# Compressed interaction network with a three-layer head over 32 embedded fields

A Trainium2 kernel in raw Bass, and a series of changes to it. Each change is traced through the code, then its result is given.

The kernel runs 1024 rows in eight tiles of 128. The pool queue gathers 32 embeddings per row into `emb`, the tensor engine transposes them into `stage`, the scalar engine copies them to `x0t`, and the sync queue stores them twice to a DRAM scratch, from which it loads shifted copies into `rolled` and unshifted ones into `xk_sb`. Each tile has six phases, two column halves times three layers: the vector and pool engines form products in `zd` and `zg` (three slots each), the tensor engine contracts them into `acc`, and the scalar engine applies Relu. The first tile, a loop over tiles 1 to 5 and the last two tiles share one body per queue, and the dense head of a tile runs inside the next one (the last tile's at the end). Inside the tiles every cross-queue order is a semaphore count written as a function of the tile; gathers run two tiles ahead and transposes one.

## The inputs

The reference program's inputs, by name, type and shape:

~~~text
dense_ctx: float32 [1024, 16]
ids: int32 [1024, 32]
tbl_0: float32 [1250, 16]
tbl_1: float32 [1000, 16]
tbl_2: float32 [1000, 16]
tbl_3: float32 [1000, 16]
tbl_4: float32 [125000, 16]
tbl_5: float32 [1250, 16]
tbl_6: float32 [12500, 16]
tbl_7: float32 [1000, 16]
tbl_8: float32 [1000, 16]
tbl_9: float32 [12500, 16]
tbl_10: float32 [1000, 16]
tbl_11: float32 [12500, 16]
tbl_12: float32 [12500, 16]
tbl_13: float32 [12500, 16]
tbl_14: float32 [1000, 16]
tbl_15: float32 [1250, 16]
tbl_16: float32 [1000, 16]
tbl_17: float32 [125000, 16]
tbl_18: float32 [1250, 16]
tbl_19: float32 [1000, 16]
tbl_20: float32 [12500, 16]
tbl_21: float32 [12500, 16]
tbl_22: float32 [12500, 16]
tbl_23: float32 [1250, 16]
tbl_24: float32 [125000, 16]
tbl_25: float32 [1000, 16]
tbl_26: float32 [125000, 16]
tbl_27: float32 [1000, 16]
tbl_28: float32 [12500, 16]
tbl_29: float32 [125000, 16]
tbl_30: float32 [1250, 16]
tbl_31: float32 [1000, 16]
W_top1: float32 [208, 512]
b_top1: float32 [512]
W_top2: float32 [512, 256]
b_top2: float32 [256]
W_top3: float32 [256, 1]
L0_rec_W0: float32 [32, 32, 64]
L0_rec_W1: float32 [32, 64, 64]
L0_rec_W2: float32 [32, 64, 64]
~~~

## The kernel

This version passes the check below.

~~~python
from contextlib import ExitStack
import numpy as np
import concourse.bass as bass
from concourse import mybir
F32 = mybir.dt.float32
I32 = mybir.dt.int32
U32 = mybir.dt.uint32
ALU = mybir.AluOpType
ACT = mybir.ActivationFunctionType
AX_X = mybir.AxisListType.X
P = 128
FIELDS = 32
DIM = 16
BATCH = 1024
MAPS = 64
TB = 128
TILES = BATCH // TB
HALF = 512
STREAM = 2 * HALF
COLS = TB * DIM
NCH = FIELDS * MAPS // P
BASES = [0, 4, 8, 12, 13, 1, 2, 3, 5, 6, 7, 9, 10, 11, 14, 15]
L0CH = 5
H1, H2 = 512, 256
DENSE = 16
ZD_ROWS = MAPS + DENSE
PHASES = [(0, 0), (1, 0), (0, 1), (1, 1), (0, 2), (1, 2)]
POOL_CHUNKS = [0, 0, 4, 2, 4, 2]
POOL_CHUNKS_FIRST = [0, 0, 0, 2, 4, 2]
ZD_BUFS = 3
ZG_BUFS = 3
GATHERS_AFTER = [9, 1, 1, 1, 5, 1, 14]
DMA_RING = 8192
class Plan:
    def __init__(self, pool_chunks, like=None):
        self.phases = []
        nd = ng = 0
        for p, (_, layer) in enumerate(PHASES):
            n = L0CH if layer == 0 else NCH
            first_pool = n - pool_chunks[p]
            dve = [("dve", nd + i, j, min(2, first_pool - j)) for i, j in enumerate(range(0, first_pool, 2))]
            pool = [("pool", ng + i, j, 1) for i, j in enumerate(range(first_pool, n))]
            order, taken = [], 0
            for i, item in enumerate(dve):
                order.append(item)
                while taken < len(pool) and (taken + 1) * len(dve) <= (i + 1) * (len(pool) + 1):
                    order.append(pool[taken])
                    taken += 1
            self.phases.append((dve, pool, order + pool[taken:]))
            nd += len(dve)
            ng += len(pool)
        self.total = {"dve": nd, "pool": ng}
        self.steady = self.total if like is None else like.total
        self.end = {who: [sum(len(x[k]) for x in self.phases[:p + 1]) for p in range(6)]
                    for k, who in enumerate(("dve", "pool"))}
    def slot(self, who, n):
        bufs = ZD_BUFS if who == "dve" else ZG_BUFS
        return (n + self.steady[who] - self.total[who]) % bufs
STEADY = Plan(POOL_CHUNKS)
FIRST = Plan(POOL_CHUNKS_FIRST, like=STEADY)
def is_first(t):
    return isinstance(t, int) and t == 0
def plan_of(t):
    return FIRST if is_first(t) else STEADY
def count(who, t, n):
    if is_first(t):
        return n
    return STEADY.total[who] * t + (FIRST.total[who] - STEADY.total[who] + n)
def freed_at(who, t, n):
    plan = plan_of(t)
    slot = plan.slot(who, n)
    before = [x for x in range(n) if plan.slot(who, x) == slot]
    if before:
        return count(who, t, before[-1] + 1)
    if is_first(t):
        return None
    last = max(x for x in range(STEADY.total[who]) if STEADY.slot(who, x) == slot)
    return count(who, t, last + 1 - STEADY.total[who])
def build_cin_tower(nc, ids, dense_t, tables, w0a, w0b, w0c, w12, wtop1, btop1, wtop2, btop2, wtop3,
                    eye, eye2, out):
    with ExitStack() as ctx:
        def sb(name, shape, dt=F32):
            return ctx.enter_context(nc.sbuf_tensor(name, shape, dt))
        def psum(name, shape):
            return ctx.enter_context(nc.psum_tensor(name, shape, F32))
        def sem(name):
            return ctx.enter_context(nc.semaphore(name))
        rolled = sb("rolled", [P, NCH, COLS])
        zd = sb("zd", [P, ZD_BUFS, 2, STREAM])
        zg = sb("zg", [P, ZG_BUFS, STREAM])
        xk_sb = sb("xk_sb", [P, 2, STREAM])
        relu_ab = sb("relu_ab", [P, 2, HALF])
        x0t = sb("x0t", [P, FIELDS * DIM // P, TB])
        emb = sb("emb", [P, FIELDS * DIM])
        ids_sb = sb("ids_sb", [P, TILES, FIELDS], I32)
        ids_tile = sb("ids_tile", [P, FIELDS], I32)
        w0 = sb("w0", [P, L0CH, MAPS])
        w0rev = sb("w0rev", [P, L0CH - 1, MAPS])
        w12_sb = sb("w12_sb", [P, 2, NCH, MAPS])
        wt1a = sb("wt1a", [P, H1])
        wt1b = sb("wt1b", [ZD_ROWS, H1])
        wt2 = sb("wt2", [P, H1 // P, H2])
        wt3 = sb("wt3", [P, H2 // P])
        bt1 = sb("bt1", [P, H1 // P])
        bt2 = sb("bt2", [P, H2 // P])
        eye_sb = sb("eye_sb", [P, P])
        eye2_sb = sb("eye2_sb", [P, MAPS])
        zpart = sb("zpart", [P, 3, 2, TB])
        z01 = sb("z01", [P, TB])
        z2d = sb("z2d", [ZD_ROWS, TB])
        h1 = sb("h1", [P, H1 // P, TB])
        h2 = sb("h2", [P, H2 // P, TB])
        y_sb = sb("y_sb", [1, TB])
        acc = psum("acc", [P, 2, HALF])
        xk_ps = psum("xk_ps", [P, 2, STREAM])
        stage = psum("stage", [P, FIELDS * DIM // P, TB])
        mlp = psum("mlp", [P, HALF])
        scratch = nc.dram_tensor("x0_scratch", [2, FIELDS, DIM, TB], F32, kind="Internal").ap()
        out_row = out.rearrange("b o -> o b")
        const_in = sem("const_in")
        const_count = 16 * 17
        w0_zeroed = sem("w0_zeroed")
        w0_ready = sem("w0_ready")
        ids_in = sem("ids_in")
        ids_copied = sem("ids_copied")
        gathered = sem("gathered")
        transposed = sem("transposed")
        x0t_ready = sem("x0t_ready")
        base_in = [sem("base_x_in"), sem("base_y_in")]
        base_ps = sem("base_ps")
        scratch_in = sem("scratch_in")
        rolled_in = [[sem(f"rolled_{'xy'[s]}{j}_in") for j in range(NCH)] for s in range(2)]
        zd_ready = sem("zd_ready")
        zd_used = sem("zd_used")
        zg_ready = sem("zg_ready")
        zg_used = sem("zg_used")
        xk_ps_ready = sem("xk_ps_ready")
        xk_sb_ready = sem("xk_sb_ready")
        relu_ready = sem("relu_ready")
        reduced = sem("reduced")
        dense_in = sem("dense_in")
        zsum_done = sem("zsum_done")
        zsum_sb = sem("zsum_sb")
        h1_done = sem("h1_done")
        h1_sb = sem("h1_sb")
        h2_done = sem("h2_done")
        h2_sb = sem("h2_sb")
        y_done = sem("y_done")
        y_ready = sem("y_ready")
        out_done = sem("out_done")
        block = ctx.enter_context(nc.Block())
        def twice(x, w):
            return bass.AP(x.tensor, x.offset, [x.ap[0], [0, w], x.ap[-1]])
        @block.sync
        def _(sp):
            def known(value):
                return value if isinstance(value, int) else sp.snap(sp.to_reg(value))
            def at(t):
                return t * TB if isinstance(t, int) else sp.snap(t * TB)
            def load_dense(first):
                sp.dma_start(z2d[MAPS:ZD_ROWS, :], dense_t[:, bass.ds(first, TB)]).then_inc(dense_in, 16)
            def store_y(m):
                first = at(m)
                sp.wait_ge(y_ready, m + 1)
                sp.dma_start(out_row[:, bass.ds(first, TB)], y_sb[:, :]).then_inc(out_done, 16)
            def store_scratch(tiles):
                sp.wait_ge(x0t_ready, tiles)
                for copy in range(2):
                    sp.dma_start(scratch[copy].rearrange("(g f) d b -> (f d) g b", g=x0t.shape[1]),
                                 x0t[:, :, :]).then_inc(scratch_in, 16)
            def rows_from(first, s, step):
                return bass.AP(scratch.tensor, scratch.offset + first * COLS + s * STREAM,
                               [[COLS, FIELDS], [step * COLS, 4], [1, STREAM]])
            def load_base(s):
                sp.dma_start(xk_sb[:, s, :], rows_from(0, s, 0)).then_inc(base_in[s], 16)
            def load_rolled(s, j):
                sp.dma_start(rolled[:, j, s * STREAM:(s + 1) * STREAM],
                             rows_from(BASES[j], s, 1)).then_inc(rolled_in[s][j], 16)
            first = L0CH
            load_order = ([(0, j) for j in range(-1, first)] + [(1, j) for j in range(-1, first)]
                          + [(0, j) for j in range(first, NCH)] + [(1, j) for j in range(first, NCH)])
            sp.dma_start(ids_sb[:, 0, :], ids[0:TB, :]).then_inc(ids_in, 16)
            sp.dma_start(ids_sb[:, 1:, :], ids[TB:, :].rearrange("(t b) f -> b t f", b=TB)).then_inc(ids_in, 16)
            sp.dma_start(eye_sb[:, :], eye).then_inc(const_in, 16)
            sp.wait_ge(w0_zeroed, 2)
            sp.dma_start(w0[:, 0:L0CH - 1, :], w0a).then_inc(const_in, 16)
            sp.dma_start(w0rev[:, 1:, :], w0b[:, 1:, :]).then_inc(const_in, 16)
            for q in range(1, 4):
                sp.dma_start(w0rev[q:P:4, 0, :], w0b[q:P:4, 0, :]).then_inc(const_in, 16)
            sp.dma_start(w0[3:P:4, L0CH - 1, :], w0c).then_inc(const_in, 16)
            sp.dma_start(w12_sb[:, 0, :, :], w12[0]).then_inc(const_in, 16)
            sp.dma_start(w12_sb[:, 1, :, :], w12[1]).then_inc(const_in, 16)
            sp.dma_start(wt1a[:, :], wtop1[0:P, :]).then_inc(const_in, 16)
            sp.dma_start(wt1b[:, :], wtop1[P:P + ZD_ROWS, :]).then_inc(const_in, 16)
            sp.dma_start(wt2[:, :, :], wtop2.rearrange("(c p) n -> p c n", p=P)).then_inc(const_in, 16)
            sp.dma_start(wt3[:, :], wtop3).then_inc(const_in, 16)
            sp.dma_start(bt1[:, :], btop1).then_inc(const_in, 16)
            sp.dma_start(bt2[:, :], btop2).then_inc(const_in, 16)
            sp.dma_start(eye2_sb[:, :], eye2).then_inc(const_in, 16)
            sp.dma_start(z2d[MAPS:ZD_ROWS, :], dense_t[:, 0:TB]).then_inc(const_in, 16)
            store_scratch(1)
            sp.wait_ge(scratch_in, 32)
            for s, j in load_order:
                if j < 0:
                    load_base(s)
                else:
                    load_rolled(s, j)
            def tile(t, ahead=True):
                if ahead:
                    dve_count, pool_count, x0t_count = (
                        known(count("dve", t, plan_of(t).end["dve"][3])),
                        known(count("pool", t, plan_of(t).end["pool"][3])), known(t + 2))
                    sp.wait_ge(zd_ready, dve_count)
                    sp.wait_ge(zg_ready, pool_count)
                    store_scratch(x0t_count)
                if not is_first(t):
                    first = at(t)
                    sp.wait_ge(h1_done, t)
                    load_dense(first)
                if ahead:
                    freed = {}
                    for s in range(2):
                        dve_items, pool_items, _ = plan_of(t).phases[4 + s]
                        for _, n, j, w in dve_items:
                            for c in range(w):
                                freed[(s, j + c)] = (zd_ready, count("dve", t, n + 1))
                        for _, n, j, _ in pool_items:
                            freed[(s, j)] = (zg_ready, count("pool", t, n + 1))
                    base_free = [known(count("pool", t, plan_of(t).end["pool"][4 + s])) for s in range(2)]
                    sp.wait_ge(scratch_in, 32 * (t + 2))
                    for s, j in load_order:
                        if j < 0:
                            sp.wait_ge(zg_ready, base_free[s])
                            load_base(s)
                        else:
                            sp.wait_ge(*freed[(s, j)])
                            load_rolled(s, j)
                if not is_first(t):
                    store_y(t - 1)
            tile(0)
            with sp.Fori(1, TILES - 2) as t:
                tile(t)
            tile(TILES - 2)
            tile(TILES - 1, ahead=False)
            store_y(TILES - 1)
            sp.wait_ge(out_done, 16 * TILES)
        @block.gpsimd
        def _(pool):
            def gather(index, f):
                pool.indirect_dma_start(emb[:, f * DIM:(f + 1) * DIM], None, tables[f],
                                        bass.IndirectOffsetOnAxis(index[:, f:f + 1].bitcast(U32), 0)
                                        ).then_inc(gathered, 16)
            def product(t, p, n, j):
                s, layer = PHASES[p]
                free = freed_at("pool", t, n)
                if free is not None:
                    pool.wait_ge(zg_used, free)
                if layer == 1 or is_first(t):
                    pool.wait_ge(rolled_in[s][j], 16 * (t + 1))
                nc.gpsimd.tensor_tensor(zg[:, plan_of(t).slot("pool", n), :],
                                        rolled[:, j, s * STREAM:(s + 1) * STREAM],
                                        xk_sb[:, s, :], ALU.mult).then_inc(zg_ready, 1)
            pool.wait_ge(ids_in, 32)
            for f in range(FIELDS):
                gather(ids_sb[:, 0, :], f)
            pool.wait_ge(transposed, 1)
            for f in range(FIELDS):
                gather(ids_sb[:, 1, :], f)
            def tile(t, ahead2=True):
                plan = plan_of(t)
                start = plan.total["pool"] - len(GATHERS_AFTER)
                gathers_made = 0
                for p in range(2, 6):
                    if plan.phases[p][1]:
                        pool.wait_ge(xk_sb_ready, 16 * t + 4 * (p - 1))
                    for _, n, j, _ in plan.phases[p][1]:
                        if ahead2 and n == start - 1:
                            pool.wait_ge(gathered, 16 * FIELDS * (t + 2))
                        if ahead2 and n == start:
                            if not is_first(t):
                                pool.wait_ge(ids_copied, t)
                            pool.wait_ge(transposed, t + 2)
                        product(t, p, n, j)
                        if ahead2 and n == start - 1 and not is_first(t):
                            nc.gpsimd.tensor_copy(ids_tile[:, :], ids_sb[:, t + 2, :]).then_inc(ids_copied, 1)
                        if ahead2 and n >= start:
                            upto = sum(GATHERS_AFTER[:n - start + 1])
                            for f in range(gathers_made, upto):
                                gather(ids_sb[:, 2, :] if is_first(t) else ids_tile, f)
                            gathers_made = upto
            tile(0)
            with pool.Fori(1, TILES - 2) as t:
                tile(t)
            tile(TILES - 2, ahead2=False)
            tile(TILES - 1, ahead2=False)
        @block.vector
        def _(dve):
            nc.vector.memset(w0[:, L0CH - 1, :], 0.0).then_inc(w0_zeroed, 1)
            nc.vector.memset(w0rev[:, 0, :], 0.0).then_inc(w0_zeroed, 1)
            dve.wait_ge(const_in, const_count)
            nc.vector.tensor_tensor(w0[:, 0:L0CH - 1, :], w0[:, 0:L0CH - 1, :], w0rev[:, :, :],
                                    ALU.add).then_inc(w0_ready, 1)
            def reduce_d(t, p):
                s, layer = PHASES[p]
                dve.wait_ge(relu_ready, 6 * t + (p + 1))
                nc.vector.tensor_reduce(zpart[:, layer, s, :],
                                        relu_ab[:, s, :].rearrange("p (d b) -> p b d", b=TB),
                                        AX_X, ALU.add).then_inc(reduced, 1)
            def tile(t):
                y0, x1, y1, x2, y2 = plan_of(t).end["dve"][0:5]
                reduces = {y0: (t - 1, 5), x1 + 4: (t, 0), y1: (t, 1), y1 + 3: (t, 2), x2 + 3: (t, 3),
                           y2 + 3: (t, 4)}
                for p, (s, layer) in enumerate(PHASES):
                    if layer == 0:
                        dve.wait_ge(base_ps, 4 * t + 2 * (s + 1))
                    else:
                        dve.wait_ge(xk_ps_ready, 16 * t + 4 * (p - 1))
                    for _, n, j, w in plan_of(t).phases[p][0]:
                        free = freed_at("dve", t, n)
                        if free is not None:
                            dve.wait_ge(zd_used, free)
                        for c in range(j, j + w):
                            if layer == 0 or (layer == 1 and c >= L0CH):
                                dve.wait_ge(rolled_in[s][c], 16 * (t + 1))
                        nc.vector.tensor_tensor(zd[:, plan_of(t).slot("dve", n), 0:w, :],
                                                rolled[:, j:j + w, s * STREAM:(s + 1) * STREAM],
                                                twice(xk_ps[:, s, :], w), ALU.mult).then_inc(zd_ready, 1)
                        if n in reduces and not (is_first(t) and reduces[n][1] == 5):
                            if reduces[n][1] == 0 and not is_first(t):
                                dve.wait_ge(zsum_done, t)
                            reduce_d(*reduces[n])
            tile(0)
            with dve.Fori(1, TILES - 2) as t:
                tile(t)
            tile(TILES - 2)
            tile(TILES - 1)
            reduce_d(TILES - 1, 5)
        @block.scalar
        def _(act):
            def transposes_to_sb(t):
                act.wait_ge(transposed, t + 1)
                if not is_first(t):
                    act.wait_ge(scratch_in, 32 * t)
                nc.scalar.copy(x0t[:, :, :], stage[:, :, :]).then_inc(x0t_ready, 1)
            def base_to_ps(t, s):
                if not is_first(t):
                    act.wait_ge(zd_ready, count("dve", t, STEADY.end["dve"][4 + s] - STEADY.end["dve"][5]))
                act.wait_ge(base_in[s], 16 * (t + 1))
                for h in range(2):
                    nc.scalar.copy(xk_ps[:, s, h * HALF:(h + 1) * HALF],
                                   xk_sb[:, s, h * HALF:(h + 1) * HALF]).then_inc(base_ps, 1)
            def evacuate(t, p):
                s, layer = PHASES[p]
                who, n, _, _ = plan_of(t).phases[p][2][-1]
                act.wait_ge(zd_used if who == "dve" else zg_used, count(who, t, n + 1))
                if layer < 2:
                    for dst, ready in ((xk_ps, xk_ps_ready), (xk_sb, xk_sb_ready)):
                        for h in range(2):
                            for copy in range(2):
                                nc.scalar.activation(
                                    dst[copy * MAPS:(copy + 1) * MAPS, s, h * HALF:(h + 1) * HALF],
                                    acc[h * MAPS:(h + 1) * MAPS, s, :], ACT.Relu).then_inc(ready, 1)
                if not (is_first(t) and p < 2):
                    act.wait_ge(reduced, 6 * t + (p - 1))
                nc.scalar.activation(relu_ab[:, s, :], acc[:, s, :], ACT.Relu).then_inc(relu_ready, 1)
            def zsum_to_sb(m):
                act.wait_ge(zsum_done, m + 1)
                nc.scalar.copy(z01[:, :], mlp[:, 0:TB]).then_inc(zsum_sb, 1)
                nc.scalar.copy(z2d[0:MAPS, :], mlp[0:MAPS, TB:2 * TB]).then_inc(zsum_sb, 1)
            def h1_to_sb(m):
                act.wait_ge(h1_done, m + 1)
                for c in range(H1 // P):
                    nc.scalar.activation(h1[:, c, :], mlp[:, c * TB:(c + 1) * TB], ACT.Relu,
                                         bias=bt1[:, c:c + 1]).then_inc(h1_sb, 1)
            def h2_to_sb(m):
                act.wait_ge(h2_done, m + 1)
                for c in range(H2 // P):
                    nc.scalar.activation(h2[:, c, :], mlp[:, c * TB:(c + 1) * TB], ACT.Relu,
                                         bias=bt2[:, c:c + 1]).then_inc(h2_sb, 1)
            def y_to_sb(m):
                act.wait_ge(y_done, m + 1)
                if not is_first(m):
                    act.wait_ge(out_done, 16 * m)
                nc.scalar.copy(y_sb[:, :], mlp[0:1, 0:TB]).then_inc(y_ready, 1)
            act.wait_ge(const_in, const_count)
            transposes_to_sb(0)
            base_to_ps(0, 0)
            def tile(t, ahead=True):
                zero = is_first(t)
                base_to_ps(t, 1)
                evacuate(t, 0)
                evacuate(t, 1)
                if not zero:
                    zsum_to_sb(t - 1)
                evacuate(t, 2)
                if ahead:
                    transposes_to_sb(t + 1)
                if not zero:
                    h1_to_sb(t - 1)
                evacuate(t, 3)
                if not zero:
                    h2_to_sb(t - 1)
                evacuate(t, 4)
                if not zero:
                    y_to_sb(t - 1)
                if ahead:
                    base_to_ps(t + 1, 0)
                evacuate(t, 5)
            tile(0)
            with act.Fori(1, TILES - 2) as t:
                tile(t)
            tile(TILES - 2)
            tile(TILES - 1, ahead=False)
            zsum_to_sb(TILES - 1)
            h1_to_sb(TILES - 1)
            h2_to_sb(TILES - 1)
            y_to_sb(TILES - 1)
        @block.tensor
        def _(pe):
            def transpose(t):
                pe.wait_ge(gathered, 16 * FIELDS * (t + 1))
                if not is_first(t):
                    pe.wait_ge(x0t_ready, t)
                for g in range(FIELDS * DIM // P):
                    last = nc.tensor.transpose(stage[:, g, :], emb[:, g * P:(g + 1) * P], eye_sb[:, :])
                last.then_inc(transposed, 1)
            def phase(t, p):
                s, layer = PHASES[p]
                plan = plan_of(t)
                order = plan.phases[p][2]
                if not (is_first(t) and p < 2):
                    pe.wait_ge(relu_ready, 6 * t + (p - 1))
                for i, (who, n, j, w) in enumerate(order):
                    pe.wait_ge(zd_ready if who == "dve" else zg_ready, count(who, t, n + 1))
                    slot = plan.slot(who, n)
                    for c in range(w):
                        weights = w0[:, j + c, :] if layer == 0 else w12_sb[:, layer - 1, j + c, :]
                        for h in range(2):
                            z = zd[:, slot, c, :] if who == "dve" else zg[:, slot, :]
                            last = nc.tensor.matmul(acc[h * MAPS:(h + 1) * MAPS, s, :], weights,
                                                    z[:, h * HALF:(h + 1) * HALF],
                                                    start=(i == 0 and c == 0),
                                                    stop=(i == len(order) - 1 and c == w - 1))
                    last.then_inc(zd_used if who == "dve" else zg_used, 1)
            def zsum(m):
                pe.wait_ge(reduced, 6 * (m + 1))
                if not is_first(m):
                    pe.wait_ge(y_ready, m)
                for dst, layer in ((mlp[0:MAPS, 0:TB], 0), (mlp[MAPS:P, 0:TB], 1), (mlp[0:MAPS, TB:2 * TB], 2)):
                    for s in range(2):
                        last = nc.tensor.matmul(dst, eye2_sb[:, :], zpart[:, layer, s, :],
                                                start=(s == 0), stop=(s == 1))
                last.then_inc(zsum_done, 1)
            def mlp1(m):
                pe.wait_ge(zsum_sb, 2 * (m + 1))
                if not is_first(m):
                    pe.wait_ge(dense_in, 16 * m)
                for c in range(H1 // P):
                    dst = mlp[:, c * TB:(c + 1) * TB]
                    nc.tensor.matmul(dst, wt1a[:, c * P:(c + 1) * P], z01[:, :], start=True, stop=False)
                    last = nc.tensor.matmul(dst, wt1b[:, c * P:(c + 1) * P], z2d[:, :], start=False, stop=True)
                last.then_inc(h1_done, 1)
            def mlp2(m):
                pe.wait_ge(h1_sb, 4 * (m + 1))
                for c in range(H2 // P):
                    for k in range(H1 // P):
                        last = nc.tensor.matmul(mlp[:, c * TB:(c + 1) * TB], wt2[:, k, c * P:(c + 1) * P],
                                                h1[:, k, :], start=(k == 0), stop=(k == H1 // P - 1))
                last.then_inc(h2_done, 1)
            def mlp3(m):
                pe.wait_ge(h2_sb, 2 * (m + 1))
                for k in range(H2 // P):
                    last = nc.tensor.matmul(mlp[0:1, 0:TB], wt3[:, k:k + 1], h2[:, k, :],
                                            start=(k == 0), stop=(k == H2 // P - 1))
                last.then_inc(y_done, 1)
            pe.wait_ge(const_in, const_count)
            transpose(0)
            pe.wait_ge(w0_ready, 1)
            def tile(t, ahead=True):
                zero = is_first(t)
                phase(t, 0)
                phase(t, 1)
                if not zero:
                    zsum(t - 1)
                phase(t, 2)
                if ahead:
                    transpose(t + 1)
                if not zero:
                    mlp1(t - 1)
                phase(t, 3)
                if not zero:
                    mlp2(t - 1)
                phase(t, 4)
                if not zero:
                    mlp3(t - 1)
                phase(t, 5)
            tile(0)
            with pe.Fori(1, TILES - 2) as t:
                tile(t)
            tile(TILES - 2)
            tile(TILES - 1, ahead=False)
            zsum(TILES - 1)
            mlp1(TILES - 1)
            mlp2(TILES - 1)
            mlp3(TILES - 1)
def layout(inputs):
    p = np.arange(P)
    base = np.array(BASES)
    m = (base[:, None] + p[None, :] % 4 + p[None, :] // 4) % FIELDS
    h = np.broadcast_to(p % MAPS, m.shape)
    w12 = np.stack([np.asarray(inputs[f"L0_rec_W{n}"])[m, h].transpose(1, 0, 2) for n in (1, 2)])
    W0 = np.asarray(inputs["L0_rec_W0"])
    h0 = np.broadcast_to(p // 4, m.shape)
    w0a = W0[m, h0].transpose(1, 0, 2)[:, 0:L0CH - 1]
    w0b = W0[h0, m].transpose(1, 0, 2)[:, 0:L0CH - 1]
    w0c = W0[m, h0].transpose(1, 0, 2)[3:P:4, L0CH - 1]
    return {
        "ids": np.asarray(inputs["ids"]),
        "dense_t": np.asarray(inputs["dense_ctx"]).T,
        **{f"tbl_{f}": np.asarray(inputs[f"tbl_{f}"]) for f in range(FIELDS)},
        "w0a": w0a, "w0b": w0b, "w0c": w0c, "w12": w12,
        "wtop1": np.asarray(inputs["W_top1"]), "btop1": np.asarray(inputs["b_top1"]).reshape(-1, P).T,
        "wtop2": np.asarray(inputs["W_top2"]), "btop2": np.asarray(inputs["b_top2"]).reshape(-1, P).T,
        "wtop3": np.asarray(inputs["W_top3"]).reshape(-1, P).T,
        "eye": np.eye(P, dtype=np.float32), "eye2": np.tile(np.eye(MAPS, dtype=np.float32), (2, 1)),
    }
def kernel(**inputs):
    from concourse import bacc
    from concourse.bass_utils import run_bass_kernel_spmd
    arrays = {f"{k}_in": np.ascontiguousarray(v) for k, v in layout(inputs).items()}
    nc = bacc.Bacc("TRN2", target_bir_lowering=False, num_devices=1,
                   dynamic_dma_scratch_size=DMA_RING)
    aps = {k[:-3]: nc.dram_tensor(k, v.shape, mybir.dt.from_np(v.dtype), kind="ExternalInput").ap()
           for k, v in arrays.items()}
    out = nc.dram_tensor("y_out", (BATCH, 1), F32, kind="ExternalOutput").ap()
    tables = [aps.pop(f"tbl_{f}") for f in range(FIELDS)]
    build_cin_tower(nc, tables=tables, out=out, **aps)
    r = run_bass_kernel_spmd(nc, [arrays], core_ids=[0])
    return r.results[0]["y_out"]
~~~

## The check

Each version is built for the chip and then run in the instruction-level simulator with its race detector on. The run must end, and the outputs must be finite and agree with the reference within bounds. A version can fail by a data race (a PSUM bank conflict among them), a semaphore race, a deadlock, NaN or inf, wrong values, a read of memory that it has not written, or a refusal by the build. The simulator fills memory that was never written with NaN and refuses most reads of bytes that still belong to an earlier tile.

## Change 1, to the kernel above

~~~diff
--- before.py
+++ after.py
@@ -29,7 +29,6 @@
 POOL_CHUNKS_FIRST = [0, 0, 0, 2, 4, 2]
 ZD_BUFS = 3
 ZG_BUFS = 3
-GATHERS_AFTER = [9, 1, 1, 1, 5, 1, 14]
 DMA_RING = 8192
 class Plan:
     def __init__(self, pool_chunks, like=None):
@@ -268,7 +267,7 @@
                 gather(ids_sb[:, 1, :], f)
             def tile(t, ahead2=True):
                 plan = plan_of(t)
-                start = plan.total["pool"] - len(GATHERS_AFTER)
+                start = 1 if is_first(t) else 3
                 gathers_made = 0
                 for p in range(2, 6):
                     if plan.phases[p][1]:
@@ -284,7 +283,7 @@
                         if ahead2 and n == start - 1 and not is_first(t):
                             nc.gpsimd.tensor_copy(ids_tile[:, :], ids_sb[:, t + 2, :]).then_inc(ids_copied, 1)
                         if ahead2 and n >= start:
-                            upto = sum(GATHERS_AFTER[:n - start + 1])
+                            upto = FIELDS * (n - start + 1) // (plan.total["pool"] - start)
                             for f in range(gathers_made, upto):
                                 gather(ids_sb[:, 2, :] if is_first(t) else ids_tile, f)
                             gathers_made = upto
@@ -389,13 +388,15 @@
                 zero = is_first(t)
                 base_to_ps(t, 1)
                 evacuate(t, 0)
+                if ahead and not zero:
+                    transposes_to_sb(t + 1)
                 evacuate(t, 1)
                 if not zero:
                     zsum_to_sb(t - 1)
                 evacuate(t, 2)
-                if ahead:
+                if zero:
                     transposes_to_sb(t + 1)
-                if not zero:
+                else:
                     h1_to_sb(t - 1)
                 evacuate(t, 3)
                 if not zero:
@@ -479,13 +480,15 @@
             def tile(t, ahead=True):
                 zero = is_first(t)
                 phase(t, 0)
+                if ahead and not zero:
+                    transpose(t + 1)
                 phase(t, 1)
                 if not zero:
                     zsum(t - 1)
                 phase(t, 2)
-                if ahead:
+                if zero:
                     transpose(t + 1)
-                if not zero:
+                else:
                     mlp1(t - 1)
                 phase(t, 3)
                 if not zero:
~~~

The change replaces the `GATHERS_AFTER` list with an even spread of gathers, and in later tiles makes `start` earlier and moves `transpose(t + 1)` and `transposes_to_sb(t + 1)` to follow phase 0. Two things are to be checked: whether the pool's wait on `transposed` at `n == start` can be met before phase 2 needs that product, and whether `ids_tile` is rewritten only after gathers reading it finish.

In a later tile `STEADY` gives phase 2 the pool products 0 to 3. With `start` at 3, the wait for `transposed` at t + 2 stands before the last of them, which `phase(t, 2)` consumes as the ninth of its ten items. The tensor queue reaches `transpose(t + 1)` between phases 0 and 1. That call needs `gathered` at 512(t + 2), the last 32 gathers of which are all issued in tile t - 1 because `upto` ends at 32 * 9 // 9 = 32 (32 * 7 // 7 in the first tile), and `x0t_ready` at t + 1, raised in tile t - 1. Neither needs product 3, so the wait is met. In the first tile `start` is 1, a phase 3 product, and `transpose(t + 1)` follows phase 2.

The copy into `ids_tile` follows product 2. Before that product the pool waits for `gathered` at 512(t + 2): 32 gathers for each of tiles 0 to t + 1, 16 counts each. No further gather has been issued, so this full count means that every reader of `ids_tile` has finished. `pool.wait_ge(ids_copied, t)` then holds the next gathers behind the copy.

Verdict: it passes the check.

Result: the version passed the check.

## Change 2, to the kernel above

~~~diff
--- before.py
+++ after.py
@@ -393,9 +393,9 @@
                 if not zero:
                     zsum_to_sb(t - 1)
                 evacuate(t, 2)
-                if ahead:
+                if zero:
                     transposes_to_sb(t + 1)
-                if not zero:
+                else:
                     h1_to_sb(t - 1)
                 evacuate(t, 3)
                 if not zero:
~~~

The change makes the scalar engine call `transposes_to_sb(t + 1)` after `evacuate(t, 2)` only in the first tile, leaving `h1_to_sb(t - 1)` for the others. Two things are to be checked: whether `x0t_ready` reaches every count that `transpose` and `store_scratch` await, and whether `x0t` holds the next tile's fields each time `store_scratch` sends it.

`x0t_ready` is raised by the copy in `transposes_to_sb`. The scalar queue calls it once before its tiles and once in `tile(0)`, since `zero` is true only there, so the count stops at 2. `transpose(t + 1)` asks for t + 1, which tile 1 still gets. `store_scratch(x0t_count)` asks for t + 2, so in tile 1 the sync queue wants 3 and parks.

Behind that wait stand `load_base` and `load_rolled` for tile 2. `base_in[0]` therefore stays at 32, while the scalar queue's `base_to_ps(t + 1, 0)` in tile 1 asks for 16 * 3 = 48. `base_ps` stays at 8, and the vector queue, entering tile 2, asks for 4 * 2 + 2 = 10. The tensor queue finishes tile 1 and waits for tile 2's first vector product; the pool waits for `evacuate(2, 0)`. Every queue is parked.

As for contents, the stores that are sent carry tile 0 and tile 1 correctly. Tile 2's fields never leave `stage`, and the kernel deadlocks.

Verdict: it deadlocks.

Result: the version deadlocked.

~~~text
DeadlockException: Deadlock detected!
simulate(): machine quiescent with 23 timeline(s) still parked — deadlock:
  The program has branches, so an instruction said to be still to come may never run.
  Core 0: SP is stuck at I-208 (DMACopy, kernel.py:169): x0t_ready (Sem107) is 2 and must be >= 3. Everything found on this core that adds to it has run; ACT I-1598 (TensorCopy, kernel.py:344) is the last in program order.
  Core 0: PE is stuck at I-2121 (Matmult, kernel.py:440): zd_ready (Sem144) is 66 and must be >= 67. DVE I-1137 (TensorTensor, kernel.py:325) adds 1 on each pass of its loop, and DVE is stuck in that loop at I-2982; 95 more instructions would add to it.
  Core 0: ACT is stuck at I-1732 (TensorCopy, kernel.py:350): base_x_in (Sem108) is 32 and must be >= 48. SP I-228 (DMACopy, kerne
~~~

## Change 3, to the kernel above

~~~diff
--- before.py
+++ after.py
@@ -483,9 +483,9 @@
                 if not zero:
                     zsum(t - 1)
                 phase(t, 2)
-                if ahead:
+                if zero:
                     transpose(t + 1)
-                if not zero:
+                else:
                     mlp1(t - 1)
                 phase(t, 3)
                 if not zero:
~~~

The change makes the tensor engine call `transpose(t + 1)` after phase 2 only in the first tile, leaving `mlp1(t - 1)` for the others. Two things are to be checked: whether `emb` is read into `stage` for each tile before later gathers overwrite it, and whether `transposed` reaches every count that `transposes_to_sb` and the pool queue await.

Tile 2's fields are gathered into `emb` during tile 0, once `transposed` has reached 2. In tile 1 the gathers that would replace them stand behind `pool.wait_ge(transposed, t + 2)`, before product 5. `emb` is thus not overwritten, but with `zero` false the tensor queue takes only `mlp1(t - 1)`, so it is not read either.

`transposed` gains 1 from `transpose(0)` ahead of the tiles and 1 from `tile(0)`, and ends at 2. In tile 1 two queues ask for 3: the scalar queue after `evacuate(t, 2)` and the pool before product 5. Products 0 to 4 bring `zg_ready` to 8 + 5 = 13. `phase(t, 3)` takes product 5 as the seventh of its nine items and needs 14, so the tensor queue stops; the sync queue needs the same 14 ahead of `store_scratch`. `zd_used` stands at 34 + 17 = 51, and the vector queue's product 20 needs product 17's slot, at 52. The tensor queue alone raises `transposed`, and the rest of its stream holds no `transpose`, so all five queues stay parked.

Verdict: it deadlocks.

Result: the version deadlocked.

~~~text
DeadlockException: Deadlock detected!
simulate(): machine quiescent with 14 timeline(s) still parked — deadlock:
  The program has branches, so an instruction said to be still to come may never run.
  Core 0: PL is stuck at I-801 (RegisterAlu, just before kernel.py:260): transposed (Sem106) is 2 and must be >= 3. Everything found on this core that adds to it has run; PE I-1984 (Matmult, kernel.py:425) is the last in program order.
  Core 0: ACT is stuck at I-1689 (RegisterAlu, just before kernel.py:344): transposed (Sem106) is 2 and must be >= 3. Everything found on this core that adds to it has run; PE I-1984 (Matmult, kernel.py:425) is the last in program order.
[cut]
~~~

## Change 4, on top of change 1

~~~diff
--- before.py
+++ after.py
@@ -394,9 +394,9 @@
                 if not zero:
                     zsum_to_sb(t - 1)
                 evacuate(t, 2)
-                if zero:
+                if ahead:
                     transposes_to_sb(t + 1)
-                else:
+                if not zero:
                     h1_to_sb(t - 1)
                 evacuate(t, 3)
                 if not zero:
~~~

The change makes the scalar engine call `transposes_to_sb(t + 1)` after `evacuate(t, 2)` in every tile with `ahead` set, while the call after `evacuate(t, 0)` in later tiles stays. Two things are to be checked: whether `x0t` is never written while a `store_scratch` transfer may be reading it, and whether each `x0t_ready` count awaited by `transpose` and `store_scratch` stands for the tile they mean.

In tile 1 the scalar queue calls `transposes_to_sb(t + 1)` twice, and each call writes all of `x0t` after waiting for `transposed` at 3 and `scratch_in` at 32 * 2 = 64. That 64 covers the stores of tiles 0 and 1. It covers neither the first call's write nor the store that this write releases.

The first call raises `x0t_ready` to 3, the second to 4, so counts run ahead of tiles. Between the calls no queue has waited for the 3: `store_scratch` first awaits phase 3's last vector product, and the next `transpose` lies in tile 2. The scalar queue's own wait for `reduced` at 6t + 1 leads back through `relu_ready` to the last activation of `evacuate(t, 0)`, one instruction before the first copy. The second write is unordered against the first: a data race. Both carry the same `stage` bytes through one FIFO queue, so this pair alone would not harm a chip.

The unordered store comes later: vector products 15 to 18, 8192 columns, precede it, against nine 512-column activations.

Verdict: it fails with a data race.

Result: the version failed with a data race.

~~~text
RaceCondition: Single-core race (core 0)
WRITE(x0t) without proper synchronization with prior op WRITE(x0t) which is Activation instruction #58, but this WRITE is only synchronized with Activation instructions through #57.
Prior Instruction I-1660 : ACT TensorCopy wait:S[scratch_in]>=R[Activation_tmp_1657] out=[dt.float32@x0t_set:[[512, 128], [1, 512]]] in=[dt.float32@stage_set:[[512, 128], [1, 512]]]  update:S[x0t_ready]++1
Current Instruction I-1694 : ACT TensorCopy wait:S[scratch_in]>=R[Activation_tmp_1657] out=[dt.float32@x0t_set:[[512, 128], [1, 512]]] in=[dt.float32@stage_set:[[512, 128], [1, 512]]]  update:S[x0t_ready]++1
~~~
